# A change to a kernel

A Trainium2 kernel in raw Bass. Each change is traced through the code before it is run; then its result is given, and at the end why.

## The inputs

From the reference program:

~~~python
kernel_name = 'mk_lm_tower_d2_tok_ids1024_r4_f1807c'
~~~

The reference program's inputs, by name, type and shape:

~~~text
x: int32 [2, 1024]
L0_tok_emb: float32 [8000, 256]
L0_tok_Wq: float32 [256, 256]
L0_tok_bq: float32 [256]
L0_tok_Wk: float32 [256, 256]
L0_tok_bk: float32 [256]
L0_tok_Wv: float32 [256, 256]
L0_tok_bv: float32 [256]
L0_tok_Wo: float32 [256, 256]
L0_tok_bo: float32 [256]
L0_attn_Wq: float32 [256, 256]
L0_attn_bq: float32 [256]
L0_attn_Wk: float32 [256, 256]
L0_attn_bk: float32 [256]
L0_attn_Wv: float32 [256, 256]
L0_attn_bv: float32 [256]
L0_attn_Wo: float32 [256, 256]
L0_attn_bo: float32 [256]
L0_attn_Wqs: float32 [3, 16]
L0_attn_bqs: float32 [3]
L0_attn_Wks: float32 [3, 16]
L0_attn_bks: float32 [3]
L0_attn_Wvs: float32 [3, 16]
L0_attn_bvs: float32 [3]
L0_attn_temp: float32 []
L0_ffn_clip_x: float32 [1]
L0_ffn_clip_down: float32 [1]
L0_ffn_w_gate: float32 [704, 256]
L0_ffn_w_up: float32 [704, 256]
L0_ffn_w_down: float32 [256, 704]
L1_attn_norm_weight: float32 [256]
L1_attn_router_w: float32 [8, 256]
L1_attn_router_b: float32 [8]
L1_attn_w_hg: float32 [8, 512, 256]
L1_attn_w_out: float32 [8, 256, 256]
L1_ffn_Wqkv: float32 [6, 256, 3072]
L1_ffn_q_scale: float32 [6, 64]
L1_ffn_k_scale: float32 [6, 64]
L1_ffn_Wo: float32 [6, 1024, 256]
L1_ffn_ln_g: float32 [6, 256]
L1_ffn_ln_b: float32 [6, 256]
L1_ffn_W1: float32 [6, 256, 1364]
L1_ffn_b1: float32 [6, 1364]
L1_ffn_W2: float32 [6, 682, 256]
L1_ffn_b2: float32 [6, 256]
~~~

## The kernel

This version passes the check below. Parts that the changes do not touch are left out, as marked.

~~~python
from contextlib import ExitStack
import numpy as np
import concourse.bass as bass
from concourse import mybir
P = 128
D = 256
BATCH = 2
SEQ = 1024
TOK = BATCH * SEQ
TILES = TOK // P
QT = SEQ // P
DC = D // P
CH = 512
CHUNKS = TOK // CH
HEADS = 16
HD = D // HEADS
VOCAB = 8000
ITERS = BATCH * HEADS
VW = 32
# ... lines 20 to 27 left out
class Core:
    def __init__(self, nc, ctx, ins, out):
        self.nc, self.ctx, self.ins, self.out = nc, ctx, ins, out
        self.n = 0
    def sem(self, name):
        self.n += 1
        return self.nc.alloc_semaphore(name=f"{name}_{self.n}")
    def sb(self, ctx, name, shape, dt=F32):
        self.n += 1
        return ctx.enter_context(self.nc.sbuf_tensor(f"{name}_{self.n}", shape, dt))
def wait(eng, sem, value):
    if isinstance(value, int) and value <= 0:
# ... lines 40 to 46 stand in the diff
    qs, ks = at
    for blk in range(4):
# ... lines 49 to 55 stand in the diff
        idf = c.sb(ctx, "idf", [P, 2, TILES])
        row = c.sb(ctx, "row", [P, TILES], I32)
        XT = c.sb(ctx, "XT", [P, 2, DC, CH])
        wq = c.sb(ctx, "wq", [P, 2, DC, D])
        wv = c.sb(ctx, "wv", [P, DC, D])
        bqk = c.sb(ctx, "bqk", [P, 2, DC])
# ... lines 62 to 78 stand in the diff
                with nc.allow_non_contiguous_dma(reason="token ids, 8 KB once, and bias columns"):
                    sp.dma_start(ids[:, :], ins["x"].rearrange("b (t p) -> p (b t)", p=P)).then_inc(ids_loaded, 16)
                    sp.dma_start(c.ident[:, :], ins["identity"]).then_inc(ident_loaded, 16)
                    for i, name in enumerate(("q", "k")):
                        sp.dma_start(wq[:, i, :, :], ins[f"L0_tok_W{name}_T"].rearrange("(k p) n -> p k n", p=P)).then_inc(qk_loaded, 16)
                        sp.dma_start(bqk[:, i, :], ins[f"L0_tok_b{name}"].rearrange("(k p) -> p k", p=P)).then_inc(qk_loaded, 16)
                    sp.dma_start(wv[:, :, :], ins["L0_tok_Wv_T"].rearrange("(k p) n -> p k n", p=P)).then_inc(v_loaded, 16)
# ... lines 86 to 108 stand in the diff
                for t in range(TILES):
                    pool.indirect_dma_start(
                        out=c.X[:, t, :], out_offset=None, in_=ins["L0_tok_emb"],
                        in_offset=bass.IndirectOffsetOnAxis(ap=row[:, t:t + 1], axis=0)).then_inc(gathered[t // PAIR], 16)
            @block.tensor
            def _(pe):
                def turn(g):
# ... lines 116 to 119 left out
                    for i in range(PAIR):
                        for k in range(DC):
                            mm = pe.transpose(c.PS[:, g % 2, (PAIR * k + i) * P:(PAIR * k + i + 1) * P],
                                              c.X[:, PAIR * g + i, k * P:(k + 1) * P], c.ident[:, :])
                    mm.then_inc(turned, 1)
                def query_key(n):
                    ch, which, m = units[n]
# ... lines 127 to 129 left out
                    wait(pe, qk_high, n - 1)
                    for k in range(DC):
                        mm = pe.matmul(c.PS[:, 4 + n % 2, :], wq[:, which, k, m * P:(m + 1) * P], XT[:, ch % 2, k, :],
                                       start=(k == 0), stop=(k == DC - 1))
                    mm.then_inc(qk_done, 1)
# ... lines 135 to 147 left out
                for ch in range(CHUNKS):
                    for u in range(4):
                        query_key(4 * ch + u)
                        if u in (0, 2) and ch + 1 < CHUNKS:
# ... lines 152 to 155 left out
            def _(act):
                act.wait_ge(ident_loaded, 16)
                nothing = c.ident[:, :].rearrange("p (o f) -> p o f", o=1).to_broadcast([P, RING * SEQ // P, P])
                act.activation(qs[:, :, :].rearrange("p r (a f) -> p (r a) f", f=P), nothing, ACT.Copy, scale=0.0).then_inc(cleared, 1)
                act.activation(ks[:, :, :].rearrange("p r (a f) -> p (r a) f", f=P), nothing, ACT.Copy, scale=0.0).then_inc(cleared, 1)
                act.wait_ge(scaled, 1)
                for n, (ch, which, m) in enumerate(units):
                    bias = bqs[:, m:m + 1] if which == 0 else bqk[:, 1, m:m + 1]
# ... lines 164 to 172 stand in the diff
                dve.tensor_copy(idf[:, 0, :], ids[:, :]).then_inc(id_step, 1)
                dve.wait_ge(id_step, 1)
                dve.tensor_scalar(idf[:, 1, :], idf[:, 0, :], 0.0, float(VOCAB), ALU.is_lt, ALU.mult).then_inc(id_step, 1)
# ... lines 176 to 179 left out
                def take(g):
                    dve.wait_ge(turned, g + 1)
                    if g >= 4:
                        dve.wait_ge(qk_done, 4 * (g // 2 - 1))
                        dve.wait_ge(v_done, 2 * (g // 2 - 1))
                    at = (g % 2) * PAIR * P
                    dve.tensor_copy(XT[:, (g // 2) % 2, :, at:at + PAIR * P],
                                    c.PS[:, g % 2, :].rearrange("p (k t) -> p k t", k=DC)).then_inc(taken, 1)
# ... lines 188 to 194 stand in the diff
                    dve.tensor_tensor(V[:, b * HEADS:(b + 1) * HEADS, q:q + PAIR, 0:HD].rearrange("p h q d -> p q h d"),
                                      c.PS[:, 6 + g % 2, :].rearrange("p (q h d) -> p q h d", q=PAIR, h=HEADS),
                                      bv[:, :, :].rearrange("p (o h) d -> p o h d", o=1).to_broadcast([P, PAIR, HEADS, HD]), ALU.add).then_inc(v_out, 1)
                dve.memset(V[:, :, :, HD:HD + 1], 1.0)
                dve.memset(V[:, :, :, HD + 1:VW], 0.0)
# ... lines 200 to 206 left out
                for ch in range(CHUNKS):
                    for u in range(4):
                        if u in (1, 3) and ch + 1 < CHUNKS:
                            take(2 * ch + 2 + u // 2)
                        split(4 * ch + u)
                        if u in (1, 3):
                            add_bias(2 * ch + u // 2)
# ... lines 214 to 219 stand in the diff
def load_spin_weights(c, sp, s):
    ins, pre, loaded = c.ins, "L0_attn", s["loaded"]
    for i, name in enumerate(("q", "k")):
        sp.dma_start(s["wq"][:, i, :, :], ins[f"{pre}_W{name}_T"].rearrange("(k p) n -> p k n", p=P)).then_inc(loaded, 16)
        sp.dma_start(s["bqk"][:, i, :], ins[f"{pre}_b{name}"].rearrange("(k p) -> p k", p=P)).then_inc(loaded, 16)
    sp.dma_start(s["wv"][:, :, :], ins[f"{pre}_Wv_T"].rearrange("(k p) n -> p k n", p=P)).then_inc(loaded, 16)
    sp.dma_start(s["bv"][:, :, :], ins[f"{pre}_bv"].rearrange("(o h d) -> o h d", o=1, h=HEADS).to_broadcast([P, HEADS, HD])).then_inc(loaded, 16)
    sp.dma_start(s["factor"][:, :], ins[f"{pre}_temp"].rearrange("(o d) -> o d", o=1).to_broadcast([P, 1])).then_inc(loaded, 16)
    sp.dma_start(s["stacks"][:, :, :, :], ins["spin_w"].rearrange("s (k p) n -> p s k n", p=P)).then_inc(loaded, 16)
    sp.dma_start(s["sbias"][:, :], ins["spin_b"]).then_inc(loaded, 16)
    sp.dma_start(s["bqk"][:, 2, :], ins[f"{pre}_bv"].rearrange("(k p) -> p k", p=P)).then_inc(loaded, 16)
# ... lines 231 to 237 stand in the diff
        CT = c.sb(ctx, "CT", [P, 2, DC, PAIR * P])
        XT = c.sb(ctx, "XT", [P, 2, DC, CH])
        stats = c.sb(ctx, "stats", [P, TILES, 6])
        moments = c.sb(ctx, "moments", [P, TILES, 2])
        shifted = c.sb(ctx, "shifted", [P, TILES])
# ... lines 243 to 263 stand in the diff
        units = [(ch, which, m) for ch in range(CHUNKS) for which in range(2) for m in range(DC)]
# ... lines 265 to 270 stand in the diff
            @block.sync
            def _(sp):
# ... lines 273 to 304 stand in the diff
                pool.wait_ge(power_set, 1)
                for ch in range(CHUNKS):
# ... lines 307 to 312 left out
            def _(pe):
                def turn(kind, g):
                    at = turns.index((kind, g))
                    if at >= 2:
                        before, g2 = turns[at - 2]
                        pe.wait_ge(c_taken if before == "c" else x_taken, g2 + 1)
                    if kind == "x":
                        pe.wait_ge(normed, PAIR * g + PAIR)
                    for i in range(PAIR):
                        t = PAIR * g + i
                        for k in range(DC):
                            src = c.X[:, t, k * P:(k + 1) * P] if kind == "x" else context[:, t % QT, t // QT * D + k * P:t // QT * D + (k + 1) * P]
                            mm = pe.transpose(c.PS[:, at % 2, (PAIR * k + i) * P:(PAIR * k + i + 1) * P], src, c.ident[:, :])
                    mm.then_inc(c_turned if kind == "c" else x_turned, 1)
# ... lines 327 to 334 left out
                def query_key(n):
                    ch, which, m = units[n]
                    pe.wait_ge(x_taken, 2 * ch + 2)
                    wait(pe, qk_high, n - 1)
                    for k in range(DC):
                        mm = pe.matmul(c.PS[:, 4 + n % 2, :], s["wq"][:, which, k, m * P:(m + 1) * P], XT[:, ch % 2, k, :],
                                       start=(k == 0), stop=(k == DC - 1))
                    mm.then_inc(qk_done, 1)
# ... lines 343 to 360 left out
                    mm.then_inc(fold_done, 1)
                def spin(ch, i):
                    n = spins * ch + i
                    if n < 2:
                        pe.wait_ge(fold_out, 2 * spins)
                    wait(pe, spin_out, n - 1)
                    for k in range(DC):
# ... lines 368 to 384 stand in the diff
                    out_projection(2 * ch)
                    out_projection(2 * ch + 1)
                out_chunk(0)
                out_chunk(1)
                pe.wait_ge(s["loaded"], 16 * SPIN_LOADS)
# ... lines 390 to 406 left out
            def _(act):
# ... lines 408 to 411 left out
                def take_x(g):
                    act.wait_ge(x_turned, g + 1)
                    if g >= 4:
                        ch = g // 2 - 2
                        act.wait_ge(qk_done, 4 * ch + 4)
# ... lines 417 to 419 left out
                    act.activation(XT[:, (g // 2) % 2, :, at:at + PAIR * P],
                                   c.PS[:, turn_bank("x", g), :].rearrange("p (k t) -> p k t", k=DC), ACT.Copy).then_inc(x_taken, 1)
                def take_query_key(n):
                    ch, which, m = units[n]
                    bias = bqs[:, m:m + 1] if which == 0 else s["bqk"][:, 1, m:m + 1]
# ... lines 425 to 443 stand in the diff
                take_x(1)
                take_context(4)
# ... lines 446 to 461 left out
            def _(dve):
                def add_output(g):
                    dve.wait_ge(projected, g + 1)
                    dve.tensor_tensor(c.H[:, PAIR * g:PAIR * g + PAIR, :], c.PS[:, 2, :].rearrange("p (t d) -> p t d", t=PAIR),
                                      w["bo"][:, :].rearrange("p (o d) -> p o d", o=1).to_broadcast([P, PAIR, D]), ALU.add).then_inc(added, 1)
                def count(ch):
                    for t in range(4 * ch, 4 * ch + 4):
                        dve.wait_ge(added, t // PAIR + 1)
                        dve.bn_stats(stats[:, t, :], c.H[:, t, :]).then_inc(counted, 1)
# ... lines 471 to 473 left out
                def norm(ch):
                    dve.wait_ge(rstd_ready, ch + 1)
                    for t in range(4 * ch, 4 * ch + 4):
                        dve.tensor_scalar(c.X[:, t, :], c.H[:, t, :], moments[:, t, 0:1], rstd[:, t:t + 1],
                                          ALU.subtract, ALU.mult).then_inc(normed, 1)
# ... lines 479 to 485 stand in the diff
                    dve.tensor_tensor(V[:, b * HEADS:(b + 1) * HEADS, q:q + PAIR, 0:HD].rearrange("p h q d -> p q h d"),
# ... lines 487 to 515 stand in the diff
                    count(ch)
                out_chunk(0)
                dve.wait_ge(s["loaded"], 16 * SPIN_LOADS)
# ... lines 519 to 530 left out
                norm(2)
                out_chunk(3)
                project_chunk(1)
# ... lines 534 to 539 stand in the diff
        V = c.sb(outer, "V", [P, ITERS, QT, VW])
        qs = c.sb(outer, "q_stack", [P, RING, SEQ], F32R)
        ks = c.sb(outer, "k_stack", [P, RING, SEQ], F32R)
        context = c.sb(outer, "context", [P, QT, ITERS * HD])
# ... lines 544 to 546 left out
        spin = outer.enter_context(ExitStack())
        s["wq"], s["wv"] = c.sb(spin, "spin_wq", [P, 2, DC, D]), c.sb(spin, "spin_wv", [P, DC, D])
        s["bqk"], s["bv"] = c.sb(spin, "spin_bqk", [P, 3, DC]), c.sb(spin, "spin_bv", [P, HEADS, HD])
        s["raw"] = c.sb(spin, "spin_raw", [P, 3, DC, D])
# ... lines 551 to 570 stand in the diff
    return m
def attend(c, V, qs, ks, scratch, loaded, context, rows, beside):
    nc = c.nc
    HALVES = SEQ // CH
    UNITS = HALVES * QT
    QUARTERS = 4
# ... lines 577 to 579 left out
    ctx = ExitStack()
    vh = c.sb(ctx, "v_head", [P, RING, QT, VW])
# ... lines 582 to 593 left out
    row_loaded = [c.sem(f"row_loaded{r}") for r in range(RING)]
# ... lines 595 to 609 left out
    def over_heads(eng, step, last, others):
        for t in range(RING):
# ... lines 612 to 614 left out
        with eng.Fori(1, ITERS // RING) as turn:
            for u in range(RING):
                step(turn * RING + u, u, turn)
        for t in range(ITERS // RING * RING, ITERS + last):
            if t in others:
                others[t](eng)
            step(t, t % RING, t // RING)
    def stage(t, u, turn, lag):
        if isinstance(t, int) and not 0 <= t - lag < ITERS:
            return None
        return t - lag, (u - lag) % RING, (turn if u >= lag else turn - 1)
    with nc.Block() as block:
        @block.sync
        def _(sp):
            def load(h):
                it, r, turn = h
                wait(sp, st_done, UNITS * (it - RING) + UNITS)
                stack_loads(c, sp, (qs, ks), scratch, it, r, rows, loaded)
            def place_row(h):
                it, r, turn = h
                sp.wait_ge(row_taken, it + 1)
                sp.dma_start(qs[P - 1:P, r, :].rearrange("o (a t) -> o a t", a=QT).bitcast(F32),
                             neg_row[:, r % 2, :].bitcast(F32)).then_inc(row_loaded[r], 16)
            def step(t, u, turn):
# ... lines 639 to 641 left out
                if h0 and not (isinstance(t, int) and t < EARLY):
# ... lines 643 to 645 left out
        def _(pool):
            def take_values(h):
                it, r, turn = h
                wait(pool, pv_done, 2 * (it - RING) + 2)
                pool.tensor_copy(vh[:, r, :, :], V[:, bass.ds(it, 1), :, :].rearrange("p o q v -> p (o q) v")).then_inc(v_taken, 1)
# ... lines 651 to 656 left out
        def _(pe):
            def score_for_max(h, k):
                it, r, turn = h
                q, half = k // 2, k % 2
                if k == 0:
                    pe.wait_ge(loaded[r], 128 * turn + 128)
# ... lines 663 to 768 left out
        def _(act):
            def take_row(h):
                it, r, turn = h
                act.wait_ge(row_done, it + 1)
                if not isinstance(it, int) or it >= 2:
                    act.wait_ge(row_loaded[(r - 2) % RING], 16 * (turn if r >= 2 else turn - 1) + 16)
# ... lines 775 to 780 left out
            def exponential(h, k):
# ... lines 782 to 785 left out
                act.activation(probs[:, k // 2, (k % 2) * CH:(k % 2 + 1) * CH], ST(r, k), ACT.Exp).then_inc(exp_done, 1)
# ... lines 787 to 813 left out
        def _(dve):
            def maximum(h, k):
# ... lines 816 to 819 left out
                dve.tensor_reduce(maxima[:, k // 2, k % 2:k % 2 + 1], SM(r, k), AX.X, ALU.max).then_inc(sm_maxed, 1)
            def row_maxima(h):
# ... lines 822 to 824 left out
                dve.tensor_reduce(neg_max[:, r % 2, :], maxima[:, :, :], AX.X, ALU.max, negate=True).then_inc(max_ready, 1)
            def invert(h):
# ... lines 827 to 830 left out
                dve.reciprocal(recip[:, :].rearrange("p (c g o) -> p c g o", c=2, g=QUARTERS), view[:, :, :, HD:HD + 1]).then_inc(ctx_recip, 1)
            def finish(h):
# ... lines 833 to 836 left out
                by = recip[:, :].rearrange("p (c g o) -> p c g o", c=2, g=QUARTERS).to_broadcast([P, 2, QUARTERS, HD])
                dve.tensor_tensor(out, view[:, :, :, 0:HD], by, ALU.mult).then_inc(ctx_done, 1)
# ... lines 839 to 875 left out
IC = (INNER0 + P - 1) // P
# ... lines 877 to 882 left out
class QuantisedWeights:
    def __init__(self, c, ctx, shared):
# ... lines 885 to 899 left out
        self.cleared, self.loaded, self.biased = c.sem("ffn_cleared"), c.sem("ffn_loaded"), c.sem("h_biased")
# ... lines 901 to 903 left out
    def load(self, c, sp):
        full = IC - 1
        sp.wait_ge(self.cleared, 1)
        for w, name in enumerate(("L0_ffn_w_gate", "L0_ffn_w_up")):
            sp.dma_start(self.wide[:, w, 0:full, :], c.ins[name][0:full * P, :].rearrange("(j p) d -> p j d", p=P)).then_inc(self.loaded, 16)
            sp.dma_start(self.wide[0:INNER0 - full * P, w, full, :], c.ins[name][full * P:INNER0, :]).then_inc(self.loaded, 16)
        sp.dma_start(self.down[:, :, :], c.ins["L0_ffn_w_down"].rearrange("(m p) n -> p m n", p=P)).then_inc(self.loaded, 16)
        with c.nc.allow_non_contiguous_dma(reason="two clip factors"):
            for i, name in enumerate(("L0_ffn_clip_x", "L0_ffn_clip_down")):
                sp.dma_start(self.clips[:, i, 0:1], c.ins[name].rearrange("(o d) -> o d", o=1).to_broadcast([P, 1])).then_inc(self.loaded, 16)
# ... lines 914 to 917 left out
    def exponent(self, c, act):
        act.wait_ge(self.loaded, 16 * 7)
        act.activation(self.clips[:, :, 1], self.clips[:, :, 0], ACT.Exp, scale=-1.0).then_inc(self.clip_exp, 1)
    def round(self, c, dve):
        up, dsc, inv, clips = self.up_scale, self.dsc, self.inv, self.clips
        link = chained(dve, self.step)
        dve.wait_ge(self.loaded, 16 * 7)
        dve.tensor_reduce(up[:, :, :], self.wide[:, :, :, :], AX.X, ALU.max, apply_absolute_value=True).then_inc(self.step, 1)
        dve.tensor_reduce(dsc[:, 0, :], self.down[:, :, :], AX.X, ALU.max, apply_absolute_value=True).then_inc(self.step, 1)
# ... lines 927 to 942 left out
def join_outputs(c, context, wo, m):
    nc = c.nc
    gate_banks = [(w, j0, k) for w in range(2) for k in range(DC) for j0 in range(0, IC, 4)]
    with ExitStack() as ctx:
# ... lines 947 to 963 left out
        with nc.Block() as block:
# ... lines 965 to 1031 left out
            def _(act):
# ... lines 1033 to 1036 left out
                def take_gate(n):
# ... lines 1038 to 1040 left out
                    act.activation(m.gateT[:, w, k, at:end], c.PS[:, 4 + n % 2, 0:CH // 2].bitcast(BF16)[:, 0:end - at], ACT.Copy).then_inc(w_taken, 1)
# ... lines 1042 to 1053 left out
                for w in range(2):
                    act.activation(wq[:, w, :, :], m.wide[:, w, :, :], ACT.Copy, bias=-MAGIC).then_inc(w_rounded, 1)
                    take_context(2 + w)
                act.activation(dq[:, :, :], m.down[:, :, :], ACT.Copy, bias=-MAGIC).then_inc(w_rounded, 1)
# ... lines 1058 to 1070 left out
            def _(dve):
                def add_output(g):
                    dve.wait_ge(projected, g + 1)
                    at = slice(PAIR * g, PAIR * g + PAIR)
                    dve.tensor_tensor(c.H[:, at, :], c.PS[:, 2 + g % 2, :].rearrange("p (t d) -> p t d", t=PAIR), c.H[:, at, :], ALU.add).then_inc(added, 1)
# ... lines 1076 to 1115 left out
def feed_forward(c, m, x):
    nc, ins = c.nc, c.ins
    E = EXPERTS
    with ExitStack() as ctx:
# ... lines 1120 to 1146 left out
        x_clipped, x_magic, x_rounded, x_turned, x_taken = c.sem("x_clipped"), c.sem("x_magic"), c.sem("x_rounded"), c.sem("x_turned"), c.sem("x_taken")
# ... lines 1148 to 1153 left out
        units = [(ch, j) for ch in range(CHUNKS) for j in range(IC)]
# ... lines 1155 to 1435 left out
def recurrence(c, x, spilled):
    nc = c.nc
    E = EXPERTS
    with ExitStack() as ctx:
# ... lines 1440 to 1453 left out
        mixed_in, multiplied, summed = c.sem("mixed_in"), c.sem("multiplied"), c.sem("summed")
# ... lines 1455 to 1458 left out
        units = [(b, k) for b in range(BATCH) for k in range(DC)]
# ... lines 1460 to 1462 left out
        with nc.Block() as block:
# ... lines 1464 to 1565 left out
            def _(dve):
                def mix(n):
                    b, o = units[n]
                    dst = x.mixed[:, b, :, :].rearrange("p k (w i) -> p k w i", w=2)[:, :, :, o * P:(o + 1) * P]
                    for e in range(E):
                        if n == 0:
                            dve.wait_ge(x.hg_loaded[e], 16)
                        src = x.whg[:, e, :, :].rearrange("p k (w i) -> p k w i", w=2)[:, :, :, o * P:(o + 1) * P]
# ... lines 1574 to 1616 left out
LIN = LH * LD
# ... lines 1618 to 1624 left out
GATE_AT = 64
def local_layers(c, spilled):
    nc, ins = c.nc, c.ins
    with ExitStack() as ctx:
        Y = c.X
        H = c.sb(ctx, "H_back", [P, TILES, D])
        V = c.sb(ctx, "V", [P, 2, LIN])
# ... lines 1632 to 1677 left out
        S = {n: c.sem(n) for n in names}
# ... lines 1679 to 1745 left out
        with nc.Block() as block:
            @block.sync
            def _(sp):
# ... lines 1749 to 1839 left out
                first = (0, 0, 0)
# ... lines 1841 to 1977 left out
            def _(pe):
# ... lines 1979 to 2017 left out
                def scores(tile, u):
                    n, j, ly = tile
                    first = j % QT == 0
# ... lines 2021 to 2162 left out
            def _(act):
# ... lines 2164 to 2177 left out
                def take_qk(tile, w, half):
# ... lines 2179 to 2184 left out
                    src = wide("qk"[w], half, j)
# ... lines 2186 to 2200 left out
                def take_k(tile, half):
# ... lines 2202 to 2204 left out
                    src = turned("kt", half, j).rearrange("p (i t) -> p i t", i=4)
# ... lines 2206 to 2224 left out
                def exponentials(tile, q):
# ... lines 2226 to 2228 left out
                    for i in range(4):
                        h = 4 * q + i
                        src = probs[:, h, :]
                        ins_ = act.activation(probs[:, h, :], src, ACT.Exp, bias=neg[:, h:h + 1], accum_out=psum_[:, h:h + 1])
                    ins_.then_inc(exp_done[q], 1)
                def gelu(tile, part):
# ... lines 2235 to 2242 left out
                    else:
                        act.activation(hg[:, 4, :], bank[:, 0:P], ACT.Gelu, bias=b1[:, W2C + 4:W2C + 5])
                        ins_ = act.activation(hg[0:TAIL1, 5, :], bank[GATE_AT:GATE_AT + TAIL1, 2 * P:3 * P], ACT.Gelu,
                                              bias=b1[GATE_AT:GATE_AT + TAIL1, W2C + 5:W2C + 6])
# ... lines 2247 to 2291 left out
            def _(dve):
# ... lines 2293 to 2338 left out
                def maxima(tile, q):
# ... lines 2340 to 2342 left out
                    src = probs[:, 4 * q:4 * q + 4, :]
# ... lines 2344 to 2480 left out
def program(nc, ins, out):
    with ExitStack() as ctx:
        c = Core(nc, ctx, ins, out)
        c.PS = ctx.enter_context(nc.psum_tensor("PS", [P, 8, CH], F32))
        c.ident = c.sb(ctx, "ident", [P, P])
        c.identb = c.sb(ctx, "identb", [P, P], BF16)
        c.X = c.sb(ctx, "X", [P, TILES, D])
        spilled = nc.dram_tensor("spilled", (P, TILES, D), F32, kind="Internal").ap()
        with ExitStack() as first:
            c.H = c.sb(first, "H", [P, TILES, D])
            shared = c.sb(first, "shared", [P, 6 * CH])
# ... lines 2492 to 2499 left out
def rotary_tables():
    half = np.arange(0, LD, 2, dtype=np.float32)
# ... lines 2502 to 2507 left out
    scale = base[None, :].astype(np.float64) ** power[:, None].astype(np.float64)
    scale = np.concatenate([scale, scale], -1)
# ... lines 2510 to 2512 left out
def layouts(inputs):
# ... lines 2514 to 2522 left out
    spin_w, spin_b = np.zeros((5, HEADS, HD, 3, 32), np.float32), np.zeros((3, 32, 5), np.float32)
    for s, (w, order) in enumerate((("q", (0, 1, 2)), ("k", (1, 2, 0)), ("k", (2, 0, 1)), ("v", (1, 2, 0)), ("v", (2, 0, 1)))):
        for comp, source in enumerate(order):
# ... lines 2526 to 2540 left out
    qs, ks = a["L1_ffn_q_scale"], a["L1_ffn_k_scale"]
# ... lines 2542 to 2559 left out
def kernel(**inputs):
# ... lines 2561 to 2564 left out
    ins = {k: nc.dram_tensor(f"in_{k}", v.shape, mybir.dt.from_np(v.dtype), kind="ExternalInput").ap()
# ... lines 2566 to 2570 left out
~~~

## The check

Each version is built for the chip and then run in the instruction-level simulator with its race detector on. The run must end, and the outputs must be finite and agree with the reference within bounds. A version can fail by a data race, a semaphore race, a deadlock, NaN or inf, wrong values, a read of memory that it has not written, or a refusal by the build. The simulator fills memory that was never written with NaN and refuses most reads of bytes that still belong to an earlier tile.

## Change 1, to the kernel above

~~~diff
--- before.py
+++ after.py
@@ -40,7 +40,8 @@
         return
     eng.wait_ge(sem, value)
 RING = 6
-EARLY = 5
+OUT_RING = 4
+EARLY = 2
 HPC = P // HD
 PAIR = 2
 def stack_loads(c, eng, at, scratch, it, r, rows, loaded):
@@ -49,7 +50,7 @@
         for dst, part in ((qs, blk // 2), (ks, 2 + blk % 2)):
             eng.dma_start(dst[32 * blk:32 * blk + rows, r, :].bitcast(F32),
                           scratch[part, bass.ds(it, 1), 0:rows, :].rearrange("o r s -> (o r) s")).then_inc(loaded[r], 16)
-def token_projections(c, V, qs, ks, scratch, loaded, w, spin_w):
+def token_projections(c, V, qs, ks, scratch, loaded, w, spin_w, stored):
     nc, ins = c.nc, c.ins
     with ExitStack() as ctx:
         ids = c.sb(ctx, "ids", [P, TILES], I32)
@@ -62,17 +63,16 @@
         bqs = c.sb(ctx, "bqs", [P, DC])
         bv = c.sb(ctx, "bv", [P, HEADS, HD])
         whole = c.sb(ctx, "whole", [P, 2, CH])
-        high = c.sb(ctx, "high", [P, 2, CH], F32R)
-        low = c.sb(ctx, "low", [P, 2, CH], F32R)
+        high, low = (c.H[:, 8 * i:8 * i + 8, :].rearrange("p t d -> p (t d)").rearrange("p (n t) -> p n t", n=OUT_RING).bitcast(F32R) for i in range(2))
         ids_loaded, ident_loaded, id_step = c.sem("ids_loaded"), c.sem("ident_loaded"), c.sem("id_step")
         qk_loaded, v_loaded, wo_loaded = c.sem("qk_loaded"), c.sem("v_loaded"), c.sem("wo_loaded")
         gathered = [c.sem(f"gathered{g}") for g in range(TILES // PAIR)]
         cleared, scaled, ident_ready = c.sem("cleared"), c.sem("scaled"), c.sem("identb_ready")
         turned, taken = c.sem("x_turned"), c.sem("x_taken")
         qk_done, qk_whole, qk_high, qk_low = c.sem("qk_done"), c.sem("qk_whole"), c.sem("qk_high"), c.sem("qk_low")
-        stored = [c.sem("stored0"), c.sem("stored1")]
         v_done, v_out = c.sem("v_done"), c.sem("v_out")
         units = [(ch, which, m) for ch in range(CHUNKS) for which in range(2) for m in range(DC)]
+        late = []
         with nc.Block() as block:
             @block.sync
             def _(sp):
@@ -86,23 +86,25 @@
                     sp.dma_start(bv[:, :, :], ins["L0_tok_bv"].rearrange("(o h d) -> o h d", o=1, h=HEADS).to_broadcast([P, HEADS, HD])).then_inc(v_loaded, 16)
                     load_output_weights(c, sp, "L0_tok", w, wo_loaded)
                     load_spin_weights(c, sp, spin_w)
-                for n, (ch, which, m) in enumerate(units):
+                def store(sp, n):
+                    ch, which, m = units[n]
                     b, off = ch // 2, (ch % 2) * CH
                     it0 = b * HEADS + m * HPC
                     for half, (src, ready) in enumerate(((high, qk_high), (low, qk_low))):
                         sp.wait_ge(ready, n + 1)
                         sp.dma_start(scratch[2 * which + half, it0:it0 + HPC, 0:HD, off:off + CH],
-                                     src[:, n % 2, :].bitcast(F32)).then_inc(stored[n % 2], 16)
-                    r = n - (len(units) - 1 - EARLY)
-                    if 0 <= r < EARLY:
+                                     src[:, n % OUT_RING, :].bitcast(F32)).then_inc(stored[n % OUT_RING], 16)
+                for n in range(len(units) - 1):
+                    store(sp, n)
+                    r = {9: 0, 11: 1}.get(n)
+                    if r is not None:
                         if r == 0:
                             sp.wait_ge(cleared, 3)
-                            for u in range(2):
-                                sp.wait_ge(stored[u], 32 * len(units) // 4)
+                            for u in range(OUT_RING):
+                                sp.wait_ge(stored[u], 16 * len(units) // OUT_RING)
                         stack_loads(c, sp, (qs, ks), scratch, r, r, HD, loaded)
-                for u in range(2):
-                    sp.wait_ge(stored[u], 32 * len(units) // 2)
                 sp.wait_ge(wo_loaded, 32)
+                late.append(lambda sp: store(sp, len(units) - 1))
             @block.gpsimd
             def _(pool):
                 pool.wait_ge(id_step, 4)
@@ -164,9 +166,9 @@
                     by = 0.25 if which == 0 else 1.0
                     act.wait_ge(qk_done, n + 1)
                     wait(act, qk_low, n - 1)
-                    wait(act, stored[n % 2], 32 * (n // 2))
+                    wait(act, stored[n % OUT_RING], 32 * (n // OUT_RING))
                     act.activation(whole[:, n % 2, :], c.PS[:, 4 + n % 2, :], ACT.Identity, bias=bias, scale=by).then_inc(qk_whole, 1)
-                    act.activation(high[:, n % 2, :], c.PS[:, 4 + n % 2, :], ACT.Identity, bias=bias, scale=by).then_inc(qk_high, 1)
+                    act.activation(high[:, n % OUT_RING, :], c.PS[:, 4 + n % 2, :], ACT.Identity, bias=bias, scale=by).then_inc(qk_high, 1)
             @block.vector
             def _(dve):
                 dve.wait_ge(ids_loaded, 16)
@@ -188,7 +190,7 @@
                 def split(n):
                     dve.wait_ge(qk_whole, n + 1)
                     dve.wait_ge(qk_high, n + 1)
-                    dve.tensor_tensor(low[:, n % 2, :], whole[:, n % 2, :], high[:, n % 2, :].bitcast(F32), ALU.subtract).then_inc(qk_low, 1)
+                    dve.tensor_tensor(low[:, n % OUT_RING, :], whole[:, n % 2, :], high[:, n % OUT_RING, :].bitcast(F32), ALU.subtract).then_inc(qk_low, 1)
                 def add_bias(g):
                     b, q = PAIR * g // QT, PAIR * g % QT
                     dve.wait_ge(v_done, g + 1)
@@ -214,6 +216,12 @@
                     if ch == 0:
                         dve.wait_ge(cleared, 2)
                         dve.memset(ks[96:P, :, :].bitcast(F32), 1.0).then_inc(cleared, 1)
+        def last_store(sp):
+            for store in late:
+                store(sp)
+            for u in range(OUT_RING):
+                sp.wait_ge(stored[u], 32 * len(units) // OUT_RING)
+        return last_store
 def load_output_weights(c, sp, pre, w, loaded):
     sp.dma_start(w["wo"][:, :, :], c.ins[f"{pre}_Wo_T"].rearrange("(k p) n -> p k n", p=P)).then_inc(loaded, 16)
     sp.dma_start(w["bo"][:, :], c.ins[f"{pre}_bo"].rearrange("(o d) -> o d", o=1).to_broadcast([P, D])).then_inc(loaded, 16)
@@ -231,7 +239,8 @@
     for i, name in enumerate(("q", "k", "v")):
         sp.dma_start(s["raw"][:, i, :, :], ins[f"{pre}_W{name}"].rearrange("(k p) n -> p k n", p=P)).then_inc(loaded, 16)
 SPIN_LOADS = 13
-def spin_projections(c, V, qs, ks, scratch, loaded, context, w, s, shared):
+SPIN_RING = 3
+def spin_projections(c, V, qs, ks, scratch, loaded, context, w, s, shared, stored):
     nc, ins = c.nc, c.ins
     spins = 5
     with ExitStack() as ctx:
@@ -243,21 +252,20 @@
         power = c.sb(ctx, "power", [P, TILES])
         rstd = c.sb(ctx, "rstd", [P, TILES])
         bqs = c.sb(ctx, "bqs", [P, DC])
-        whole, high, low = (shared[:, 2 * CH * i:2 * CH * (i + 1)].rearrange("p (n t) -> p n t", n=2) for i in range(3))
-        high, low = high.bitcast(F32R), low.bitcast(F32R)
+        whole = c.sb(ctx, "whole", [P, 2, CH])
+        high, low = (shared[:, SPIN_RING * CH * i:SPIN_RING * CH * (i + 1)].rearrange("p (n t) -> p n t", n=SPIN_RING).bitcast(F32R) for i in range(2))
         folded = c.sb(ctx, "folded", [P, spins, DC, 96])
         fold_bias = c.sb(ctx, "fold_bias", [96, spins])
         five = c.sb(ctx, "five", [96, spins, CH])
-        products = c.sb(ctx, "products", [96, 2, CH])
-        cross = c.sb(ctx, "cross", [96, CH])
         s_high = c.sb(ctx, "s_high", [96, 2, CH], F32R)
         s_low = c.sb(ctx, "s_low", [96, 2, CH], F32R)
+        last_high, last_low = (c.X[0:96, 4 * i:4 * i + 4, :].rearrange("p t d -> p (t d)").rearrange("p (n t) -> p n t", n=2).bitcast(F32R) for i in range(2))
         power_set, scaled, wo_loaded, empty_stored = c.sem("power_set"), c.sem("scaled"), c.sem("wo_loaded"), c.sem("empty_stored")
         c_turned, c_taken, projected, added = c.sem("c_turned"), c.sem("c_taken"), c.sem("projected"), c.sem("added")
         counted, moments_ready, shift_done, rstd_ready, normed = c.sem("counted"), c.sem("moments_ready"), c.sem("shift_done"), c.sem("rstd_ready"), c.sem("normed")
         x_turned, x_taken = c.sem("x_turned"), c.sem("x_taken")
         qk_done, qk_whole, qk_high, qk_low = c.sem("qk_done"), c.sem("qk_whole"), c.sem("qk_high"), c.sem("qk_low")
-        stored = [c.sem("stored0"), c.sem("stored1")]
+        late = []
         v_done, v_out, fold_done, fold_out = c.sem("v_done"), c.sem("v_out"), c.sem("fold_done"), c.sem("fold_out")
         spin_done, spin_out, multiplied, crossed = c.sem("spin_done"), c.sem("spin_out"), c.sem("multiplied"), c.sem("crossed")
         spin_high, spin_split, spin_stored = c.sem("spin_high"), c.sem("spin_split"), c.sem("spin_stored")
@@ -265,6 +273,8 @@
         origin = (0, 1, 1, 2, 2)
         turns = [("c", 0), ("c", 1), ("c", 2), ("c", 3), ("x", 0), ("x", 1), ("c", 4), ("c", 5),
                  ("x", 2), ("x", 3), ("c", 6), ("c", 7), ("x", 4), ("x", 5), ("x", 6), ("x", 7)]
+        def spin_parts(ch):
+            return (s_high, s_low) if ch + 1 < CHUNKS else (last_high, last_low)
         def turn_bank(kind, g):
             return turns.index((kind, g)) % 2
         with nc.Block() as block:
@@ -273,32 +283,39 @@
                 load_output_weights(c, sp, "L0_attn", w["next"], wo_loaded)
                 for part in range(4):
                     sp.dma_start(scratch[part, :, HD + 3, :].rearrange("(p a) s -> p a s", a=2), qs[HD:2 * HD, 0:2, :].bitcast(F32)).then_inc(empty_stored, 16)
-                for n, (ch, which, m) in enumerate(units):
+                def store(sp, n):
+                    ch, which, m = units[n]
                     b, off = ch // 2, (ch % 2) * CH
                     it0 = b * HEADS + m * HPC
                     for half, (src, ready) in enumerate(((high, qk_high), (low, qk_low))):
                         sp.wait_ge(ready, n + 1)
                         sp.dma_start(scratch[2 * which + half, it0:it0 + HPC, 0:HD, off:off + CH],
-                                     src[:, n % 2, :].bitcast(F32)).then_inc(stored[n % 2], 16)
-                    if n % 4 == 3:
-                        for which2 in range(2):
-                            sp.wait_ge(spin_split, 2 * ch + which2 + 1)
-                            for half, src in enumerate((s_high, s_low)):
-                                for comp in range(3):
-                                    sp.dma_start(scratch[2 * which2 + half, b * HEADS:(b + 1) * HEADS, HD + comp, off:off + CH],
-                                                 src[32 * comp:32 * comp + HEADS, which2, :].bitcast(F32)).then_inc(spin_stored, 16)
-                    r = n - (len(units) - 1 - EARLY)
-                    if 0 <= r < EARLY:
-                        if r == 0:
-                            sp.wait_ge(empty_stored, 64)
-                            sp.wait_ge(spin_stored, 16 * 12 * CHUNKS // 2)
-                            for u in range(2):
-                                sp.wait_ge(stored[u], 32 * len(units) // 4)
-                        stack_loads(c, sp, (qs, ks), scratch, r, r, HD + 4, loaded)
-                for u in range(2):
-                    sp.wait_ge(stored[u], 32 * len(units) // 2)
-                sp.wait_ge(spin_stored, 16 * 12 * CHUNKS)
+                                     src[:, n % SPIN_RING, :].bitcast(F32)).then_inc(stored[n % SPIN_RING], 16)
+                def store_spins(sp, ch, which):
+                    b, off = ch // 2, (ch % 2) * CH
+                    sp.wait_ge(spin_split, 2 * ch + which + 1)
+                    for half, src in enumerate(spin_parts(ch)):
+                        for comp in range(3):
+                            sp.dma_start(scratch[2 * which + half, b * HEADS:(b + 1) * HEADS, HD + comp, off:off + CH],
+                                         src[32 * comp:32 * comp + HEADS, which, :].bitcast(F32)).then_inc(spin_stored, 16)
+                for ch in range(CHUNKS):
+                    store(sp, 4 * ch)
+                    store_spins(sp, ch, 0)
+                    store(sp, 4 * ch + 1)
+                    store(sp, 4 * ch + 2)
+                    if ch == 2:
+                        sp.wait_ge(empty_stored, 64)
+                        sp.wait_ge(spin_stored, 16 * 12 * CHUNKS // 2)
+                        for u in range(SPIN_RING):
+                            sp.wait_ge(stored[u], 32 * len([n for n in range(len(units) // 2) if n % SPIN_RING == u]))
+                    if ch >= 2:
+                        stack_loads(c, sp, (qs, ks), scratch, ch - 2, ch - 2, HD + 4, loaded)
+                    if ch + 1 < CHUNKS:
+                        store_spins(sp, ch, 1)
+                        store(sp, 4 * ch + 3)
                 sp.wait_ge(wo_loaded, 32)
+                late.append(lambda sp: store_spins(sp, CHUNKS - 1, 1))
+                late.append(lambda sp: store(sp, len(units) - 1))
             @block.gpsimd
             def _(pool):
                 pool.memset(power[:, :], -0.5).then_inc(power_set, 1)
@@ -368,17 +385,17 @@
                         mm = pe.matmul(c.PS[0:96, 6 + n % 2, :], folded[:, i, k, :], XT[:, ch % 2, k, :], start=(k == 0), stop=(k == DC - 1))
                     mm.then_inc(spin_done, 1)
                 def project_chunk(ch):
+                    spin(ch, 0)
                     query_key(4 * ch)
-                    spin(ch, 0)
+                    spin(ch, 1)
                     query_key(4 * ch + 1)
-                    spin(ch, 1)
+                    spin(ch, 2)
                     values(2 * ch)
+                    spin(ch, 3)
                     query_key(4 * ch + 2)
-                    spin(ch, 2)
+                    spin(ch, 4)
                     query_key(4 * ch + 3)
-                    spin(ch, 3)
                     values(2 * ch + 1)
-                    spin(ch, 4)
                 def out_chunk(ch):
                     turn("c", 2 * ch)
                     turn("c", 2 * ch + 1)
@@ -425,19 +442,24 @@
                     by = s["factor"][:, 0:1] if which == 0 else 1.0
                     act.wait_ge(qk_done, n + 1)
                     wait(act, qk_low, n - 1)
-                    wait(act, stored[n % 2], 32 * (n // 2))
+                    wait(act, stored[n % SPIN_RING], 32 * (n // SPIN_RING))
                     act.activation(whole[:, n % 2, :], c.PS[:, 4 + n % 2, :], ACT.Identity, bias=bias, scale=by).then_inc(qk_whole, 1)
-                    act.activation(high[:, n % 2, :], c.PS[:, 4 + n % 2, :], ACT.Identity, bias=bias, scale=by).then_inc(qk_high, 1)
+                    act.activation(high[:, n % SPIN_RING, :], c.PS[:, 4 + n % 2, :], ACT.Identity, bias=bias, scale=by).then_inc(qk_high, 1)
                 def take_spin(ch, i):
                     act.wait_ge(spin_done, spins * ch + i + 1)
-                    wait(act, spin_split, 2 * ch)
+                    wait(act, spin_split, 2 * ch if i else 2 * ch - 1)
                     act.activation(five[:, i, :], c.PS[0:96, 6 + (spins * ch + i) % 2, :], ACT.Identity,
                                    bias=fold_bias[:, i:i + 1], scale=s["factor"][0:96, 0:1] if i == 0 else 1.0).then_inc(spin_out, 1)
                 def project_chunk(ch):
-                    for i in range(4):
-                        take_query_key(4 * ch + i)
-                        take_spin(ch, i)
+                    take_spin(ch, 0)
+                    take_query_key(4 * ch)
+                    take_spin(ch, 1)
+                    take_query_key(4 * ch + 1)
+                    take_spin(ch, 2)
+                    take_spin(ch, 3)
+                    take_query_key(4 * ch + 2)
                     take_spin(ch, 4)
+                    take_query_key(4 * ch + 3)
                 for g in range(4):
                     take_context(g)
                 take_x(0)
@@ -479,7 +501,7 @@
                 def split(n):
                     dve.wait_ge(qk_whole, n + 1)
                     dve.wait_ge(qk_high, n + 1)
-                    dve.tensor_tensor(low[:, n % 2, :], whole[:, n % 2, :], high[:, n % 2, :].bitcast(F32), ALU.subtract).then_inc(qk_low, 1)
+                    dve.tensor_tensor(low[:, n % SPIN_RING, :], whole[:, n % 2, :], high[:, n % SPIN_RING, :].bitcast(F32), ALU.subtract).then_inc(qk_low, 1)
                 def add_bias(g):
                     b, q = PAIR * g // QT, PAIR * g % QT
                     dve.wait_ge(v_done, g + 1)
@@ -487,29 +509,33 @@
                                       c.PS[:, 3, :].rearrange("p (q h d) -> p q h d", q=PAIR, h=HEADS),
                                       s["bv"][:, :, :].rearrange("p (o h) d -> p o h d", o=1).to_broadcast([P, PAIR, HEADS, HD]), ALU.add).then_inc(v_out, 1)
                 def split_spins(ch, which, src):
-                    wait(dve, spin_stored, 16 * 12 * ch)
-                    dve.tensor_copy(s_high[:, which, :], src).then_inc(spin_high, 1)
+                    to_high, to_low = spin_parts(ch)
+                    if ch + 1 < CHUNKS:
+                        wait(dve, spin_stored, 16 * 12 * ch)
+                    else:
+                        dve.wait_ge(x_turned, 4)
+                    dve.tensor_copy(to_high[:, which, :], src).then_inc(spin_high, 1)
                     dve.wait_ge(spin_high, 2 * ch + which + 1)
-                    dve.tensor_tensor(s_low[:, which, :], src, s_high[:, which, :].bitcast(F32), ALU.subtract).then_inc(spin_split, 1)
+                    dve.tensor_tensor(to_low[:, which, :], src, to_high[:, which, :].bitcast(F32), ALU.subtract).then_inc(spin_split, 1)
                 def cross_products(ch):
                     dve.wait_ge(spin_out, spins * ch + 4)
-                    dve.tensor_tensor(products[:, 1, :], five[:, 2, :], five[:, 3, :], ALU.mult).then_inc(multiplied, 1)
+                    dve.tensor_tensor(five[:, 2, :], five[:, 2, :], five[:, 3, :], ALU.mult).then_inc(multiplied, 1)
                     dve.wait_ge(spin_out, spins * ch + 5)
-                    dve.tensor_tensor(products[:, 0, :], five[:, 1, :], five[:, 4, :], ALU.mult).then_inc(multiplied, 1)
+                    dve.tensor_tensor(five[:, 1, :], five[:, 1, :], five[:, 4, :], ALU.mult).then_inc(multiplied, 1)
                     dve.wait_ge(multiplied, 2 * ch + 2)
-                    dve.tensor_tensor(cross[:, :], products[:, 0, :], products[:, 1, :], ALU.subtract).then_inc(crossed, 1)
+                    dve.tensor_tensor(five[:, 1, :], five[:, 1, :], five[:, 2, :], ALU.subtract).then_inc(crossed, 1)
                     dve.wait_ge(crossed, ch + 1)
                 def project_chunk(ch):
-                    split(4 * ch)
                     dve.wait_ge(spin_out, spins * ch + 1)
                     split_spins(ch, 0, five[:, 0, :])
+                    split(4 * ch)
                     split(4 * ch + 1)
                     add_bias(2 * ch)
                     split(4 * ch + 2)
+                    cross_products(ch)
+                    split_spins(ch, 1, five[:, 1, :])
                     split(4 * ch + 3)
                     add_bias(2 * ch + 1)
-                    cross_products(ch)
-                    split_spins(ch, 1, cross[:, :])
                 def out_chunk(ch):
                     add_output(2 * ch)
                     add_output(2 * ch + 1)
@@ -534,6 +560,13 @@
                 norm(3)
                 project_chunk(2)
                 project_chunk(3)
+        def last_stores(sp):
+            for store in late:
+                store(sp)
+            for u in range(SPIN_RING):
+                sp.wait_ge(stored[u], 32 * len([n for n in range(len(units)) if n % SPIN_RING == u]))
+            sp.wait_ge(spin_stored, 16 * 12 * CHUNKS)
+        return last_stores
 def attentions(c, shared):
     nc = c.nc
     with ExitStack() as outer:
@@ -551,20 +584,22 @@
         s["stacks"], s["sbias"], s["factor"] = c.sb(spin, "spin_w", [P, 5, DC, 96]), c.sb(spin, "spin_b", [96, 5]), c.sb(spin, "factor", [P, 1])
         s["loaded"] = c.sem("spin_loaded")
         spin_loaded = [c.sem(f"spin_stack_loaded{r}") for r in range(RING)]
+        second_stored = [c.sem(f"spin_stored{u}") for u in range(SPIN_RING)]
         first = nc.dram_tensor("tok_qk", (4, ITERS, HD, SEQ), F32, kind="Internal").ap()
         second = nc.dram_tensor("spin_qk", (4, ITERS, HD + 4, SEQ), F32, kind="Internal").ap()
         with nc.cleanup_on_exit():
             loaded = [c.sem(f"stack_loaded{r}") for r in range(RING)]
-            token_projections(c, V, qs, ks, first, loaded, w, s)
-            attend(c, V, qs, ks, first, loaded, context, HD, {})
-            spin_projections(c, V, qs, ks, second, spin_loaded, context, w, s, shared)
+            first_stored = [c.sem(f"stored{u}") for u in range(OUT_RING)]
+            last_store = token_projections(c, V, qs, ks, first, loaded, w, s, first_stored)
+            attend(c, V, qs, ks, first, loaded, context, HD, {"sp": {0: last_store}})
+            last_stores = spin_projections(c, V, qs, ks, second, spin_loaded, context, w, s, shared, second_stored)
         spin.close()
         with nc.cleanup_on_exit():
             with ExitStack() as weights:
                 m = QuantisedWeights(c, weights, shared)
                 attend(c, V, qs, ks, second, spin_loaded, context, HD + 4, {
                     "pool": {0: lambda pool: m.clear(c, pool), RING - 1: lambda pool: m.add_bias(c, pool, w["next"]["bo"])},
-                    "sp": {RING - 1: lambda sp: m.load(c, sp)},
+                    "sp": {0: last_stores, RING - 1: lambda sp: m.load(c, sp)},
                     "act": {ITERS + 1: lambda act: m.exponent(c, act)},
                     "dve": {ITERS + 2: lambda dve: m.round(c, dve)}})
                 join_outputs(c, context, w["next"]["wo"], m)
~~~

### Trace

1. The diff, hunk by hunk.
 - EARLY goes from 5 to 2 and OUT_RING = 4 is new.
 - token_projections: `high`/`low` move to c.H with four slots, `stored` comes from the caller, and stack loads run at n = 9 and 11. Unit 15's store is deferred through `late` to `last_store`.
 - ACT and DVE index the token ring by `n % OUT_RING`.
 - spin_projections: SPIN_RING = 3. `high`/`low` take all of `shared`, `whole` has its own tile, and `last_high`/`last_low` lie in c.X tiles 0..7. `products` and `cross` are gone, and `five` is written in place.
 - SP store order, PE `project_chunk`, ACT `project_chunk`, the `take_spin` wait and DVE order all change.
 - `last_stores` is returned. attentions allocates `second_stored` and `first_stored` and hangs the deferred stores on attend's SP step 0.

2. Token ring, sizes. `c.H[:, 8*i:8*i+8, :]` holds 8·256 = 2048 fp32, which is 4·512. The two halves cover tiles 0..7 and 8..15. In the printed code c.H is next written by spin's `add_output`, after attend.

3. Token ring, values. ACT waits `stored[n % 4]` at 32·(n//4). For n = 0 the value is 0 and is skipped; for n = 8 it is 64 (units 0 and 4); for n = 15 it is 96 on slot 3. At n = 9 SP waits 16·16/4 = 64 per slot, with units 8 and 9 already issued. Can unit 8 help slot 0 reach 64? Its store needs qk_high 9, which ACT raises only after seeing `stored[0]` at 64. It cannot. DVE's write of `low` follows qk_high, hence the same wait. The final value 32·16/4 = 128 is four units of 32.

4. attend with EARLY = 2. Heads 2..5 are loaded by `load`, whose wait is 16·(it−6)+16, not positive for them. Each head gets 8 DMAs, 128 counts, matching `pe.wait_ge(loaded[r], 128 * turn + 128)`. Heads 16 and up need unit 15. `last_store` is keyed to SP step 0 and ends with full waits, so it precedes those loads, provided the left-out lines 612 to 614 call `others` before the step.

5. Spin ring. `SPIN_RING * CH * 2` = 3072 fills `shared`'s 6·512 exactly. ACT waits 32·(n//3): n = 3 gives 32, n = 10 gives 96, n = 15 gives 160 on slot 0 (units 0, 3, 6, 9, 12). SP's mid waits are 96, 96 and 64 for units 0..7. Units 8, 9 and 10, already issued, were each gated by ACT's own wait on the same value. Final values are 192, 160 and 160. These agree.

6. Spin stores. DVE waits spin_stored at 192·ch for ch 0..2. SP's 384 at ch = 2 comes after `store_spins(sp, 2, 0)`, but that needs spin_split 5, which follows DVE's own wait for 384. For ch = 3 DVE waits `x_turned` 4: PE has transposed x groups 0..3, tiles 0..7, the tiles in which `last_high` and `last_low` lie (4·256 = 2·512 each). That write is ordered.

7. `five` in place. `take_spin(ch, 0)` waits 2ch−1, after both reads of `five[:, 0]`. The others wait 2ch, after the low part of `five[:, 1]` is formed. On DVE the `multiplied` wait separates the product into `five[:, 2]` and the product into `five[:, 1]` from the difference, and the `crossed` wait separates the difference from `split_spins`. The hazards are covered.

8. Cycles inside a chunk. PE runs s0 q0 s1 q1 s2 v s3 q2 s4 q3 v, and ACT takes s0 q0 s1 q1 s2 s3 q2 s4 q3. DVE needs s0, q0, q1, v, q2, then s4, then q3. ACT's q3 needs qk_low 2 and a ring slot, both raised earlier. No cycle appears.

9. `spin(ch, 0)` now precedes `query_key(4 * ch)`, which held `pe.wait_ge(x_taken, 2 * ch + 2)`. `spin` waits only fold_out and spin_out. Is XT ready? `turn` for c4 and c5 waits x_taken 1 and 2, for c6 and c7 it waits 3 and 4, and for x6 and x7 it waits 5 and 6. Chunk 3 needs 8. `spin(3, 0)` is n = 15 and waits spin_out 14, from ACT's `take_spin(2, 3)`. If `take_x(7)` precedes that on ACT, strict FIFO order covers it. PE's lines 390 to 406 and ACT's 446 to 461 are left out, so this remains possible only.

10. Deferred spin stores and `shared`. Unit 15 uses slot 0, columns 0..511 and 1536..2047, during attend, while Pool runs `m.clear`. QuantisedWeights receives `shared`; what `clear` writes is left out. SP's `m.load` comes later on the same queue, after full waits.

11. Semaphore lifetimes. `spin_loaded` and now `second_stored` are allocated before `with nc.cleanup_on_exit():`, because the second attend uses them. `loaded` and `first_stored` are inside, and their last use is inside. `spin_projections` is also called inside, and there it makes `qk_high`, `qk_low`, `spin_split` and `spin_stored` through `c.sem`, a bare `alloc_semaphore` with no context of its own. `last_stores` runs in the second attend, under another `cleanup_on_exit`.

12. Following that. After the scope ends, SP executes `sp.wait_ge(spin_split, 8)`, `sp.wait_ge(qk_high, 16)`, `sp.wait_ge(qk_low, 16)`, further `then_inc(spin_stored, 16)`, and a wait for 768. The removed block held `sp.wait_ge(spin_stored, 16 * 12 * CHUNKS)` inside the first scope. Now the in-scope waits reach only 384, and the six DMAs of (2,0), six of (2,1) and six of (3,0) have no completion wait before the scope closes.

13. Consequence. If the scope's exit clears its semaphores, as its name and the hoisting of `second_stored` and `spin_loaded` suggest, the clear of `spin_stored` is not ordered against 18 DMA increments. The Trainium skill's DMA page says only the full count shows that data has landed, so SP passing on proves nothing. Later waits on `qk_high` 16 would then see zero, or another owner's counts if the number is reused. The exit's code is not printed.

14. Weighing. The forecast is a semaphore race: increments of `spin_stored` left in flight across the cleanup, met before any later wait. A hang on the cleared `spin_split` or `qk_high` ranks next, then the possible XT race of step 9. If cleanup leaves the semaphores alone, the riskiest access is DVE's write to c.X tiles 0..7, closed by `dve.wait_ge(x_turned, 4)`.

Verdict before the run: it fails with a semaphore race (chance of passing: 30 in 100).

### Result

The version failed with a data race.

~~~text
RaceCondition: Single-core race (core 0)
WRITE(XT_104) without proper synchronization with prior op READ(XT_104) which is PE instruction #2412, but this WRITE is only synchronized with PE instructions through #2406.
Prior Instruction I-4900 :  PE Matmult out=[dt.float32@PS_set+3072:[[4096, 96], [1, 512]]] in=[dt.float32@XT_104_set+512:[[2048, 128], [1, 512]], dt.float32@folded_112_set+96:[[960, 128], [1, 96]]] start_tensor_calc=False stop_tensor_calc=True tile_size=(128, 128) tile_position=(0, 0)  update:S[spin_done_140]++1
Current Instruction I-5090 : ACT Activation wait:S[spin_done_140]>=5 out=[dt.float32@XT_104_set:[[2048, 128], [512, 2], [1, 256]]] in=[dt.float32@PS_set:[[4096, 128], [1, 512]], 0, 1, 0] func=ActivationFunctionType.Copy  update:S[x_taken_131]++1
Prior Instruction Traceback:
  File 
~~~

## Trying a fix

Step 9 named this fault, for chunk 3. The WRITE is ACT's `take_x(4)` (bank 0, `spin_done` at 5); the READ, PE #2412 (bank 6, `folded` +96), is `spin(2, 0)` with k = 1. Likely #2406 ends turn x4. Chunk 2 lacks `x_taken` 6.

~~~diff
--- before.py
+++ after.py
@@ -379,4 +379,6 @@
                 def spin(ch, i):
                     n = spins * ch + i
+                    if i == 0:
+                        pe.wait_ge(x_taken, 2 * ch + 2)
                     if n < 2:
                         pe.wait_ge(fold_out, 2 * spins)
~~~

Each chunk's first PE reader of XT again waits for both halves of its slot, and the later spins and values follow it in PE order. The same wait stood one matmul group later in `query_key(4 * ch)`, and ACT's `take_x` needs nothing from `spin(ch, 0)`, so no cycle is expected. The main risk is a hidden second fault: `last_stores` uses `spin_split`, `spin_stored`, `qk_high` and `qk_low` after their cleanup scope ends, and `m.clear` may touch `shared`. Chance of passing: 52 in 100.

The patched version failed with a semaphore race.

~~~text
SemaphoreRace: Pool (I-5444) clears semaphore 193:spin_stored_146 from 672 to 0 but is not ordered after these increments of it, which may then land after it:
  SP (I-4576) (incremented it to 400)
  SP (I-4577) (incremented it to 416)
  SP (I-4578) (incremented it to 432)
  SP (I-4579) (incremented it to 448)
  SP (I-4580) (incremented it to 464)
  SP (I-4581) (incremented it to 480)
  SP (I-4604) (incremented it to 496)
  SP (I-4605) (incremented it to 512)
~~~

### A second try, on top of the first

The first fault is gone: the XT race no longer shows, and another that it hid does. Pool clears `spin_stored_146` at the first scope's exit, from 672. That is 16 · 42, the seven groups of six stores up to (3, 0). The last in-scope wait asks 384, so (2, 0), (2, 1) and (3, 0) leave 18 increments uncounted; the printed lines 400 to 512 are the first eight. Steps 11 to 13 foresaw this. A wait for 672 before the exit would not do: `last_stores` still needs `spin_stored` 768, `spin_split` 8, `qk_high` 16 and `qk_low` 16 after the clear. All four must outlive the scope, as `second_stored` does, so they are allocated beside it. The token ones stay, since `last_store` runs inside its scope.

~~~diff
--- before.py
+++ after.py
@@ -265,9 +265,10 @@
         counted, moments_ready, shift_done, rstd_ready, normed = c.sem("counted"), c.sem("moments_ready"), c.sem("shift_done"), c.sem("rstd_ready"), c.sem("normed")
         x_turned, x_taken = c.sem("x_turned"), c.sem("x_taken")
-        qk_done, qk_whole, qk_high, qk_low = c.sem("qk_done"), c.sem("qk_whole"), c.sem("qk_high"), c.sem("qk_low")
+        qk_done, qk_whole = c.sem("qk_done"), c.sem("qk_whole")
+        qk_high, qk_low, spin_split, spin_stored = s["kept"]
         late = []
         v_done, v_out, fold_done, fold_out = c.sem("v_done"), c.sem("v_out"), c.sem("fold_done"), c.sem("fold_out")
         spin_done, spin_out, multiplied, crossed = c.sem("spin_done"), c.sem("spin_out"), c.sem("multiplied"), c.sem("crossed")
-        spin_high, spin_split, spin_stored = c.sem("spin_high"), c.sem("spin_split"), c.sem("spin_stored")
+        spin_high = c.sem("spin_high")
         units = [(ch, which, m) for ch in range(CHUNKS) for which in range(2) for m in range(DC)]
         origin = (0, 1, 1, 2, 2)
@@ -588,4 +589,5 @@
         spin_loaded = [c.sem(f"spin_stack_loaded{r}") for r in range(RING)]
         second_stored = [c.sem(f"spin_stored{u}") for u in range(SPIN_RING)]
+        s["kept"] = [c.sem(name) for name in ("spin_qk_high", "spin_qk_low", "spin_split", "spin_stored")]
         first = nc.dram_tensor("tok_qk", (4, ITERS, HD, SEQ), F32, kind="Internal").ap()
         second = nc.dram_tensor("spin_qk", (4, ITERS, HD + 4, SEQ), F32, kind="Internal").ap()
~~~

The first scope's exit should no longer clear the four semaphores, so their counts reach `last_stores`, whose waits for 8, 16, 16 and 768 hold. Four numbers stay taken in the later phases; the first scope needs no more than before. What remains is `m.clear` on Pool, which may write `shared` while unit 15's stores read it, and a possible shortage of semaphores later. Chance of passing: 66 in 100.

The patched version passed the check.

The XT race and the clear of `spin_stored` in flight are both gone, and the check passes; the patched version was not run on a chip. The patch cures both faults and keeps the deferred stores. What it gives up: `spin(ch, 0)` no longer runs before its chunk's XT is filled, and four semaphores outlive the first scope. Keeping `qk_high`, `qk_low` and `spin_split` was not tested apart from `spin_stored`.

## Why change 1 failed

Two rules decide the case. A reader on another engine must be ordered after the write of its buffer, by its own wait or by other waits that prove it: the architecture page of the Trainium skill says that engines synchronise only through semaphores. Before the change, `query_key(4 * ch)` ran first in each chunk, and its `x_taken` wait protected the spins behind it on PE.

A semaphore may be cleared only after the increments made on it so far have landed and every wait that needs their count has passed. Before the change, SP's full `spin_stored` wait stood inside the first scope, and nothing used the four semaphores after it.

A chip would be harmed by the first fault: in the order reported, the matmul read `XT` before chunk 2 was written, so it used chunk 0's tokens. The second would stop the kernel: after the clear at most the 18 stores in flight and the last six can still count, 384 in all, so the wait of `last_stores` for `spin_stored` 768 would never pass.

The trace in hindsight. Step 9 found the right place but worked through chunk 3, left the matter as "possible only", and step 14 ranked it third. Chunk 2 was not tried. In `turns` the entries two before ("x", 4) and ("x", 5) are ("c", 6) and ("c", 7), so those turns wait on `c_taken`; only ("x", 7) waits for `x_taken` 6. PE's calls are in left-out lines, but the race shows that this turn is not ahead of `spin(2, 0)`. `spin_out` 9 comes from `take_spin(1, 3)`, which says nothing about chunk 2.

Steps 11 to 13 hold, and the forecast of step 14 was a real fault: the second run met it once the XT race was out of the way. It comes at the scope's exit, later than the `XT` race, which is why the first run did not show it. The patched version mends both.

Step 4 has a smaller slip: "Heads 16 and up need unit 15" is too wide. Unit 15 has b = 1 and m = 1, so `it0` is 24 and only heads 24 to 31 need it. The step's conclusion about `last_store` does not change.

To carry over. When a reorder puts a consumer ahead of the call that held its ready wait, check every trip of the loop for another wait that proves the same buffer is filled, including the trip whose turns wait on a different semaphore. When work is deferred past a cleanup scope, move every semaphore whose earlier count it still needs out of that scope, and see that the increments of those that stay have landed before the clear.
